# A change to a kernel

A Trainium2 kernel in raw Bass. Each change is traced through the code before it is run; then its result is given, and at the end why.

## The inputs

From the reference program:

~~~python
kernel_name = 'mk_conv_preact_d2_conv_nchw512_r4_75d9f8'
~~~

The reference program's inputs, by name, type and shape:

~~~text
x: float32 [32, 128, 28, 28]
L0_conv_weight: float32 [128, 128, 3, 3]
L0_conv_bias: float32 [128]
L0_conv_mask_weight: float32 [128]
L0_conv_filter: float32 [128, 1]
L1_conv_ln_w: float32 [128]
L1_conv_ln_b: float32 [128]
L1_conv_q_w: float32 [128, 128]
L1_conv_k_w: float32 [128, 128]
L1_conv_v_w: float32 [128, 128]
L1_conv_o_w: float32 [128, 128]
L1_conv_W1: float32 [8, 16, 16]
L1_conv_b1: float32 [8, 1, 16]
L1_conv_ttt_ln_w: float32 [8, 16]
L1_conv_ttt_ln_b: float32 [8, 16]
L1_conv_lr_w: float32 [8, 1, 128]
L1_conv_lr_b: float32 [8, 1, 1]
L1_conv_tok_idx_delta: float32 [16]
L1_conv_post_w: float32 [128]
L1_conv_post_b: float32 [128]
~~~

## The kernel

This version passes the check below. Parts that the changes do not touch are left out, as marked.

~~~python
from contextlib import ExitStack
import numpy as np
import concourse.bass as bass
from concourse import mybir
ALU = mybir.AluOpType
ACT = mybir.ActivationFunctionType
AX = mybir.AxisListType
F32 = mybir.dt.float32
F16 = mybir.dt.float16
B, C, H, W = 32, 128, 28, 28
HW = H * W
PH, PW = H + 2, W + 2
GN_CH = 4
NH, HD, CS = 8, 16, 16
GB = 8
NG = B // GB
NCH = HW // CS
NSLOT = NCH * NG
TURN = 2
ROWS = 14
HALF = ROWS * W
# ... lines 22 to 25 left out
PROJ = 3 * C + NH
V_BIAS, V_MW, V_FILT, V_LNW, V_LNB, V_PW, V_PB = range(7)
NVEC = 7
R_G, R_B, R_LRB, R_DELTA = 0, C, 2 * C, 2 * C + NH
NROW = 2 * C + NH + CS
class Steps:
    def __init__(self, sem, names):
        self.sem, self.names = sem, names.split()
    def count(self, name, slot, back=0):
        k = len(self.names)
        if isinstance(slot, tuple):
            reg, mul, add = slot
            return reg * (mul * k) + ((add - back) * k + self.names.index(name) + 1)
        return (slot - back) * k + self.names.index(name) + 1
class Step:
    def __init__(self, sem):
        self.sem = sem
    def count(self, slot, back=0):
        if isinstance(slot, tuple):
# ... lines 45 to 50 stand in the diff
    return (slot[0], slot[1], slot[2] + d) if isinstance(slot, tuple) else slot + d
def phase(slot, m):
    return (slot[2] if isinstance(slot, tuple) else slot) % m
def exists(slot, n):
    return isinstance(slot, tuple) or 0 <= slot < n
def program(nc, x, convw, vecs, wqkvl, wo, rows, w1b1, gmat, ramp, ident, causal, blk, invtok, rope, out):
    ctx = ExitStack()
    with ctx:
        def sb(name, shape, dt=F32):
            return ctx.enter_context(nc.sbuf_tensor(name, shape, dt))
        def sem(name):
            return ctx.enter_context(nc.semaphore(name))
        def steps(name, names):
            return Steps(sem(name), names)
        def step(name):
            return Step(sem(name + "_done"))
        xres = sb("xres", [C, B, HW])
# ... lines 68 to 74 left out
        ident16 = sb("ident16", [128, 128], F16)
        blk_s = sb("blk_s", [128, 128])
        blk16 = sb("blk16", [128, 128], F16)
        causal_s = sb("causal_s", [128, CS])
        invtok_s = sb("invtok_s", [128, CS])
        rope_s = sb("rope_s", [128, 2, NCH, HD])
# ... lines 81 to 83 left out
        mv1 = sb("mv1", [C, 2, 2])
        mean_off = sb("mean_off", [C, B])
        cmb = sb("cmb", [C, B])
        gstd = sb("gstd", [C, B])
        gscale = sb("gscale", [C, B])
        gshift = sb("gshift", [C, B])
# ... lines 90 to 97 stand in the diff
        pad = (qt[:, :, :, :, :, :].rearrange("p a b c d e -> p (a b c d e)")[:, 0:4 * PH * PW]
               .rearrange("c (a k i j) -> c a k i j", a=2, k=2, j=PW))
        rc = sb("rc", [C, 2, H])
        rcw = sb("rcw", [C, 2, H])
        cen = sb("cen", [C, 8])
        ab = sb("ab", [C, 2, 2, H])
        wb = sb("wb", [128, NG, 2 * C])
        wb16 = sb("wb16", [128, NG, 2, 2 * C], F16)
        wmean = sb("wmean", [128, 2 * NH])
        tok = sb("tok", [128, CS])
        cmask = sb("cmask", [128, CS])
        fold = sb("fold", [128, CS])
        fold16 = sb("fold16", [128, CS], F16)
        nlnb = sb("nlnb", [128, C])
        ones = sb("ones", [1, 128])
        nlrb = sb("nlrb", [128, NH])
        g2 = sb("g2", [128, C])
        econst = sb("econst", [128, NH])
# ... lines 116 to 118 left out
        lst = sb("lst", [128, 2, 6])
        lmv = sb("lmv", [128, 2, 5])
        rope_a = sb("rope_a", [128, 2, 2 * C])
        rope_b = sb("rope_b", [128, 2, 2 * C])
        qk = sb("qk", [128, 4, 2 * C])
        u = sb("u", [128, 4, C])
# ... lines 125 to 133 stand in the diff
        m16 = sb("m16", [128, 2, 2, NH, 128], F16)
        xm = (m16[:, :, :, :, :].rearrange("p a b c d -> p (a b c d)").bitcast(F32)[:, 0:2 * HW]
              .rearrange("p (a n) -> p a n", a=2))
        zsq = sb("zsq", [128, C])
        zs = sb("zs", [128, 5, NH])
        xh = sb("xh", [128, C])
        xg = sb("xg", [128, C])
        gp = sb("gp", [128, 2, C])
        m12 = sb("m12", [128, 2, NH])
# ... lines 143 to 145 left out
        gr16 = sb("gr16", [128, 2, C], F16)
        osq = sb("osq", [128, C])
        osm = sb("osm", [128, 3, NH])
# ... lines 149 to 159 left out
        p_proj, p_norm, p_kt, p_qt, p_m = bank("p_proj"), bank("p_norm"), bank("p_kt", F16), bank("p_qt", F16), bank("p_m")
        p_z = [bank("p_z0"), bank("p_z1")]
        p_out = bank("p_out")
        p_conv = [[p_proj, p_norm], [p_m, p_z[0]]]
        p_gn = p_z[1]
        s_x = sem("x_loaded")
        s_first = [sem(f"x_pair_{k}_loaded") for k in range(GB // 2)]
        s_small = sem("tables_loaded")
        s_convw = sem("conv_weights_loaded")
# ... lines 169 to 174 stand in the diff
        gn_p = steps("group_norm_means", "mean var")
        gn_s = steps("group_norm_root", "root")
        cv_g = steps("image_normalised", "gx bias")
        cv_s = steps("conv_scalar", "relu high")
        cv_v = steps("conv_mask_vector", "rows cols weigh moment total floor inv ratio magic round dist absd row_part col_part masked")
        cv_p = steps("conv_pool", "mask lo")
# ... lines 181 to 193 left out
        ln_affine_done = step("ln_affine")
        project_done = step("project")
        rope_cos_done = step("rope_cos")
        rope_sin_lo_done = step("rope_sin_lo")
        rope_sin_hi_done = step("rope_sin_hi")
        rate_logit_done = step("rate_logit")
# ... lines 200 to 207 stand in the diff
        target_done = step("target")
        qk_high_done = step("qk_high")
        k_transposed_done = [step("k_transposed_0"), step("k_transposed_1")]
        q_transposed_done = [step("q_transposed_0"), step("q_transposed_1")]
        q_compact_done = step("q_compact")
        k_dot_q_done = step("k_dot_q")
# ... lines 214 to 222 left out
        state_grad_done = step("state_grad")
# ... lines 224 to 254 left out
        o_add_done = step("o_add")
# ... lines 256 to 264 left out
        def img(b):
            return b[0] * b[1] + b[2] if isinstance(b, tuple) else b
        def group_of(b):
            return (b[0], 1, 0) if isinstance(b, tuple) else b // GB
        def first_of_next(b):
            return b[0] * GB + GB if isinstance(b, tuple) else (b // GB + 1) * GB
        def next_group_image(b, k):
            return (b[0], GB, GB + k) if isinstance(b, tuple) else (b // GB + 1) * GB + k
        def one(n):
            return bass.ds(n, 1)
        def image_of(b):
            return xres[:, one(img(b)), :].rearrange("c o n -> c (o n)")
        s_apart = {}
        def apart(eng):
            if str(eng.engine) not in s_apart:
                s_apart[str(eng.engine)] = sem(f"waits_carried_{len(s_apart)}")
            eng.sem_inc(s_apart[str(eng.engine)], 1)
        def heads(ap):
            return ap.rearrange("p (h d) -> p h d", d=HD)
# ... lines 284 to 289 stand in the diff
            g = phase(slot, NG)
            if isinstance(slot, tuple):
                start = slot[0] * (TURN * CS) + (slot[2] // NG) * CS
            else:
                start = (slot // NG) * CS
            return xres[:, g * GB:(g + 1) * GB, bass.ds(start, CS)]
        LEAD, LAST = 4, 3
        def guard(step):
            return lambda s, *h: step(s, *h) if exists(s, NSLOT) else None
        def over_slots(eng, body):
            for s in range(-LEAD, TURN * NG):
                body(s)
            with eng.Fori(1, (NCH - 1) // TURN) as n:
                for g in range(TURN * NG):
                    body((n, TURN * NG, g))
            for s in range(NG * (NCH - 1), NSLOT + LAST):
                body(s)
        def over_images(eng, body):
            for b in range(GB):
                body(b, False)
            with eng.Fori(1, NG - 1) as q:
                for i in range(GB):
                    body((q, GB, i), False)
            for b in range(GB * (NG - 1), B):
                body(b, True)
        @block.sync
        def _(sp):
            for dst, src in ((vec, vecs), (gmat_s, gmat), (ramp_s, ramp)):
                sp.dma_start(dst[:, :], src).then_inc(s_small, 16)
            for k in range(GB // 2):
                sp.dma_start(xres[:, 2 * k:2 * k + 2, :], x[2 * k:2 * k + 2].rearrange("b c n -> c b n")).then_inc(s_first[k], 16)
            sp.dma_start(convw_s[:, :, :], convw.rearrange("c (t o) -> c t o", t=9)).then_inc(s_convw, 16)
            sp.wait_ge(s_small, FIRST_TABLES)
            for dst, src in ((row[:, :], rows), (wo_s[:, :], wo), (wqkvl_s[:, :], wqkvl), (ident_s[:, :], ident),
                             (blk_s[:, :], blk), (causal_s[:, :], causal), (invtok_s[:, :], invtok),
                             (rope_s[:, :, :, :], rope.rearrange("p (a n d) -> p a n d", a=2, d=HD)),
                             (w1b1_s[:, :, :], w1b1.rearrange("p (a c) -> p a c", a=2))):
                sp.dma_start(dst, src).then_inc(s_small, 16)
            for q in range(1, NG):
                if q > 1:
# ... lines 330 to 341 stand in the diff
            pool.memset(pad[:, :, :, :, :], 0.0).then_inc(s_pad, 1)
            pool.memset(eps_s[:, 0:1], 1e-5).then_inc(s_pad, 1)
            pool.memset(eps_s[:, 1:2], 1e-6).then_inc(s_pad, 1)
            pool.memset(eps_s[:, 2:3], 1e-6 * STATE_SCALE * STATE_SCALE).then_inc(s_pad, 1)
            pool.memset(econst[:, :], float(np.e)).then_inc(s_pad, 1)
            pool.memset(ones[:, :], 1.0).then_inc(s_pad, 1)
            def mask_sum(b):
                pool.wait_ge(cv_v.sem, cv_v.count("col_part", b))
                a = ab[:, phase(b, 2), 0, :].rearrange("p (i o) -> p i o", o=1).to_broadcast([C, H, W])
                c = ab[:, phase(b, 2), 1, :].rearrange("p (o j) -> p o j", o=1).to_broadcast([C, H, W])
                pool.tensor_tensor(mk[:, :].rearrange("p (i j) -> p i j", j=W), a, c, ALU.add).then_inc(cv_p.sem, 1)
            def relu_low(b):
                p = phase(b, 2)
# ... lines 355 to 360 stand in the diff
            def image(b, last):
                if exists(later(b, 2), B):
                    mask_sum(later(b, 2))
                    relu_low(later(b, 2))
            over_images(pool, image)
            @guard
# ... lines 367 to 373 left out
            def w_low(s):
                g = phase(s, 4)
                pool.wait_ge(w_high_done.sem, w_high_done.count(s))
                pool.tensor_tensor(wb16[:, g, 1, :], wb[:, g, :], wb16[:, g, 0, :], ALU.subtract).then_inc(w_low_done.sem, 1)
            @guard
            def q_bias(s):
# ... lines 380 to 382 left out
                pool.tensor_tensor(oqb[:, :], qk[:, phase(s, 4), 0:C], row[:, R_B:R_B + C], ALU.add).then_inc(q_bias_done.sem, 1)
# ... lines 384 to 388 left out
            def g_hat(s):
                pool.wait_ge(g_scaled_done.sem, g_scaled_done.count(s))
                pool.wait_ge(target_done.sem, target_done.count(s))
                pool.tensor_tensor(gp[:, 0, :], xg[:, :], u[:, phase(s, 4), :], ALU.add).then_inc(g_hat_done.sem, 1)
# ... lines 393 to 397 left out
            def g_both(s):
                pool.wait_ge(g_centre_done.sem, g_centre_done.count(s))
                pool.wait_ge(g_along_done.sem, g_along_done.count(s))
                pool.tensor_tensor(ge[:, 1, :], ge[:, 0, :], xm2[:, :], ALU.subtract).then_inc(g_both_done.sem, 1)
# ... lines 402 to 406 left out
            def o_sum_q(s):
# ... lines 408 to 410 left out
                pool.tensor_tensor(oo[:, :], ozg[:, :], oqb[:, :], ALU.add).then_inc(o_sum_q_done.sem, 1)
            @guard
            def rope_sum(s):
                pool.wait_ge(rope_sin_hi_done.sem, rope_sin_hi_done.count(s))
                if reaches(s, 4):
                    pool.wait_ge(q_bias_done.sem, q_bias_done.count(s, 4))
                if reaches(s, 4):
                    pool.wait_ge(qk_high_done.sem, qk_high_done.count(s, 4))
                pool.tensor_tensor(qk[:, phase(s, 4), :], rope_a[:, phase(s, 2), :], rope_b[:, phase(s, 2), :],
                                   ALU.add).then_inc(rope_sum_done.sem, 1)
            @guard
# ... lines 422 to 430 stand in the diff
                pool.tensor_tensor(lrt[:, phase(s, 2), 1, :], econst[:, :], lrt[:, phase(s, 2), 0, :],
                                   ALU.pow).then_inc(rate_exp_done.sem, 1)
            @guard
            def m_low(s):
                pool.wait_ge(m_high_done.sem, m_high_done.count(s))
                pool.wait_ge(m_mask_done.sem, m_mask_done.count(s))
                pool.tensor_tensor(mc16[:, phase(s, 2), 1, :], m32[:, :], mc16[:, phase(s, 2), 0, :],
                                   ALU.subtract).then_inc(m_low_done.sem, 1)
            @guard
            def xs_scale(s):
                g, p = phase(s, NG), phase(s, 2)
                dst = xs[:, p, :].rearrange("p (b t) -> p b t", t=CS)
                if not isinstance(s, tuple) and s == 0:
                    pool.wait_ge(gn_v.sem, gn_v.count("shift", NG))
# ... lines 445 to 447 left out
                pool.tensor_tensor(dst, chunk(s), gscale[:, g * GB:(g + 1) * GB].rearrange(
                    "p (b o) -> p b o", o=1).to_broadcast([C, GB, CS]), ALU.mult).then_inc(xs_scale_done.sem, 1)
            @guard
            def xs_shift(s):
                g, p = phase(s, NG), phase(s, 2)
                dst = xs[:, p, :].rearrange("p (b t) -> p b t", t=CS)
                pool.wait_ge(xs_scale_done.sem, xs_scale_done.count(s))
                pool.tensor_tensor(dst, dst, gshift[:, g * GB:(g + 1) * GB].rearrange(
                    "p (b o) -> p b o", o=1).to_broadcast([C, GB, CS]), ALU.add).then_inc(xs_shift_done.sem, 1)
            def slot(s):
# ... lines 458 to 472 left out
            over_slots(pool, slot)
        @block.scalar
        def _(act):
# ... lines 476 to 493 left out
            def relu(b):
# ... lines 495 to 499 left out
                act.activation(pad[:, phase(b, 2), 0, 1:H + 1, 1:W + 1],
                               xm[:, phase(b, 2), :].rearrange("p (i j) -> p i j", j=W), ACT.Copy).then_inc(cv_s.sem, 1)
            gn_root(0, 0, GB)
# ... lines 503 to 510 left out
            act.activation(convw16[:, 0, :, :], convw_s[:, :, :], ACT.Copy, scale=CONV_SCALE).then_inc(cw.sem, 1)
            relu(0)
            relu(1)
            def image(b, last):
                i = phase(b, GB)
# ... lines 516 to 518 left out
                    normalise(later(b, 3))
                    add_bias(later(b, 3))
                if i == 4 and not last:
                    gn_root(later(group_of(b), 1), first_of_next(b), GB)
                if exists(later(b, 2), B):
                    relu(later(b, 2))
# ... lines 525 to 530 stand in the diff
                act.wait_ge(w_step_done.sem, w_step_done.count(s))
                if reaches(s, 1):
                    act.wait_ge(o_sum_done.sem, o_sum_done.count(s, 1))
                act.activation(osq[:, :], p_z[phase(s, 2)][:, C:2 * C], ACT.Square).then_inc(o_square_done.sem, 1)
            @guard
            def z_square(s):
# ... lines 537 to 539 left out
            def o_root(s):
                act.wait_ge(o_sum_done.sem, o_sum_done.count(s))
                act.activation(osm[:, 1, :], osm[:, 0, :], ACT.Sqrt, bias=eps_s[:, 2:3], scale=1.0 / HD).then_inc(o_root_done.sem, 1)
            @guard
            def z_root(s):
                act.wait_ge(z_sum_done.sem, z_sum_done.count(s))
                act.activation(zs[:, 1, :], zs[:, 0, :], ACT.Sqrt, bias=eps_s[:, 2:3], scale=1.0 / HD).then_inc(z_root_done.sem, 1)
            @guard
            def w_high(s):
                act.wait_ge(w_step_done.sem, w_step_done.count(s))
                act.activation(wb16[:, phase(s, 4), 0, :], wb[:, phase(s, 4), :], ACT.Copy).then_inc(w_high_done.sem, 1)
            @guard
            def kt_copy(s, h):
# ... lines 553 to 555 left out
                act.activation(kt[:, phase(s, 2), h, :, :, :].rearrange("p a b c -> p (a b c)"), p_kt[:, :],
                               ACT.Copy).then_inc(kt_copy_done[h].sem, 1)
            @guard
            def qt_copy(s, h):
                act.wait_ge(q_transposed_done[h].sem, q_transposed_done[h].count(s))
                if reaches(s, 2):
                    act.wait_ge(state_out_done.sem, state_out_done.count(s, 2))
                act.activation(qt[:, phase(s, 2), h, :, :, :].rearrange("p a b c -> p (a b c)"), p_qt[:, :],
                               ACT.Copy).then_inc(qt_copy_done[h].sem, 1)
            @guard
# ... lines 566 to 574 stand in the diff
                if reaches(s, 2):
                    act.wait_ge(k_dot_q_done.sem, k_dot_q_done.count(s, 2))
                act.activation(qc[:, phase(s, 2), :, :, :].rearrange("p a h t -> p (a h t)"), p_m[:, C:3 * C],
                               ACT.Copy).then_inc(qc_copy_done.sem, 1)
            @guard
            def post_affine(s):
# ... lines 581 to 589 left out
            def g_high(s):
                act.wait_ge(g_rated_done.sem, g_rated_done.count(s))
                if reaches(s, 1):
                    act.wait_ge(state_grad_done.sem, state_grad_done.count(s, 1))
                act.activation(gr16[:, 0, :], gr[:, :], ACT.Copy).then_inc(g_high_done.sem, 1)
# ... lines 595 to 614 left out
            def m_high(s):
# ... lines 616 to 620 left out
                act.activation(mc16[:, phase(s, 2), 0, :], m32[:, :], ACT.Copy).then_inc(m_high_done.sem, 1)
            @guard
            def m_blocks_rest(s):
                act.wait_ge(m_low_done.sem, m_low_done.count(s))
                act.wait_ge(m_high_done.sem, m_high_done.count(s))
                if reaches(s, 2):
                    act.wait_ge(state_grad_done.sem, state_grad_done.count(s, 2))
                for b in range(M_SPLIT, GB):
                    last = act.activation(
                        m16[:, phase(s, 2), :, :, :].rearrange("p a h (b d) -> p (a h) b d", d=CS)[:, :, b, :],
                        mc16[:, phase(s, 2), :, :].rearrange("p a (h d) -> p (a h) d", d=CS), ACT.Copy,
                        scale=blk_s[:, b * CS:b * CS + 1])
# ... lines 633 to 640 left out
            def slot(s):
# ... lines 642 to 650 left out
                ln_root(later(s, 3))
                w_high(later(s, -3))
                post_norm(later(s, -3))
                g_high(later(s, -1))
                ln_norm(later(s, 3))
                z_square(s)
# ... lines 657 to 662 stand in the diff
        @block.vector
        def _(dve):
            def stats_half(b, h):
                if reaches(b, 1):
                    dve.wait_ge(bn1.sem, bn1.count("aggr", b, 1))
                apart(dve)
# ... lines 669 to 678 left out
            def gn_centre(i, first, n):
                cols = bass.ds(first, n)
                dve.wait_ge(gn_p.sem, gn_p.count("mean", i))
                dve.tensor_tensor(mean_off[:, cols], stat(first, n, 0), p_gn[:, 0:n], ALU.subtract).then_inc(gn_v.sem, 1)
                dve.wait_ge(gn_v.sem, gn_v.count("off", i))
                dve.tensor_tensor(cmb[:, cols], mean_off[:, cols], mean_off[:, cols], ALU.mult).then_inc(gn_v.sem, 1)
                dve.wait_ge(gn_v.sem, gn_v.count("sq", i))
                dve.tensor_tensor(cmb[:, cols], cmb[:, cols], stat(first, n, 1), ALU.add).then_inc(gn_v.sem, 1)
            def gn_scale(i, first, n):
                cols = bass.ds(first, n)
                dve.wait_ge(gn_s.sem, gn_s.count("root", i))
                apart(dve)
                dve.reciprocal(gscale[:, cols], gstd[:, cols]).then_inc(gn_v.sem, 1)
                dve.wait_ge(gn_v.sem, gn_v.count("scale", i))
                dve.scalar_tensor_tensor(out=gshift[:, cols], in0=p_gn[:, 0:n], scalar=-1.0, in1=gscale[:, cols],
# ... lines 694 to 697 left out
            def mask_sums(b):
# ... lines 699 to 702 left out
                dve.tensor_reduce(rc[:, 0, :], img2, AX.X, ALU.add).then_inc(cv_v.sem, 1)
                dve.tensor_reduce(rc[:, 1, :], img2.rearrange("c i j -> c j i"), AX.X, ALU.add).then_inc(cv_v.sem, 1)
            @when_image
            def mask_weigh(b):
                dve.wait_ge(cv_v.sem, cv_v.count("cols", b))
# ... lines 708 to 710 left out
            def mask_moment(b):
                dve.wait_ge(cv_v.sem, cv_v.count("weigh", b))
                dve.tensor_reduce(cen[:, 0:2], rcw[:, :, :], AX.X, ALU.add).then_inc(cv_v.sem, 1)
                dve.tensor_reduce(cen[:, 2:3], rc[:, 0, :], AX.X, ALU.add).then_inc(cv_v.sem, 1)
# ... lines 715 to 727 left out
            def mask_magic(b):
                dve.wait_ge(cv_v.sem, cv_v.count("ratio", b))
                dve.tensor_scalar(cen[:, 0:2], cen[:, 5:7], float(H), ROUND, ALU.min, ALU.add).then_inc(cv_v.sem, 1)
            @when_image
            def mask_round(b):
                dve.wait_ge(cv_v.sem, cv_v.count("magic", b))
                dve.tensor_scalar(cen[:, 5:7], cen[:, 0:2], ROUND, None, ALU.subtract).then_inc(cv_v.sem, 1)
            @when_image
            def mask_dist(b):
# ... lines 737 to 739 left out
                dve.tensor_tensor(ab[:, phase(b, 2), :, :], ramp_s[:, :].rearrange("c (a i) -> c a i", a=2),
                                  cen[:, 5:7].rearrange("c (a o) -> c a o", o=1).to_broadcast([C, 2, H]),
                                  ALU.subtract).then_inc(cv_v.sem, 1)
# ... lines 743 to 749 left out
            def mask_parts(b):
                p = phase(b, 2)
                dve.wait_ge(cv_v.sem, cv_v.count("absd", b))
                dve.tensor_scalar(ab[:, p, 0, :], ab[:, p, 0, :], mwn[:, 0:1], 1.0, ALU.mult, ALU.add).then_inc(cv_v.sem, 1)
# ... lines 754 to 762 left out
            def add_conv(b, h):
                dve.wait_ge(cv_t.sem, cv_t.count(f"half{h}", b))
                part = image_of(b)[:, h * HALF:(h + 1) * HALF]
                dve.scalar_tensor_tensor(out=part, in0=p_conv[phase(b, 2)][h][:, 0:HALF],
                                         scalar=1.0 / CONV_SCALE, in1=part,
                                         op0=ALU.mult, op1=ALU.add).then_inc(ev_v.sem, 1)
# ... lines 769 to 789 left out
            for b in range(GB):
# ... lines 791 to 796 left out
            gn_centre(0, 0, GB)
            gn_scale(0, 0, GB)
# ... lines 799 to 812 left out
            dve.scalar_tensor_tensor(out=convw16[:, 1, :, :], in0=convw_s[:, :, :], scalar=CONV_SCALE,
                                     in1=convw16[:, 0, :, :], op0=ALU.mult, op1=ALU.subtract).then_inc(cw.sem, 1)
# ... lines 815 to 820 left out
            prepared(dve.tensor_copy(ident16[:, :], ident_s[:, :]))
            prepared(dve.tensor_copy(blk16[:, :], blk_s[:, :]))
            prepared(dve.tensor_tensor(tok[:, :], invtok_s[:, :], row[:, R_DELTA:R_DELTA + CS], ALU.add))
            prepared(dve.tensor_scalar(tok[:, :], tok[:, :], 0.0, None, ALU.max))
            prepared(dve.tensor_tensor(cmask[:, :], causal_s[:, :], tok[:, :], ALU.mult))
            prepared(dve.tensor_reduce(fold[:, :], ident_s[:, :].rearrange("p (b t) -> p t b", t=CS), AX.X, ALU.add))
            prepared(dve.tensor_copy(fold16[:, :], fold[:, :]))
            prepared(dve.tensor_scalar(nlnb[:, :], row[:, R_B:R_B + C], -1.0, None, ALU.mult))
            prepared(dve.tensor_scalar(nlrb[:, :], row[:, R_LRB:R_LRB + NH], -1.0, None, ALU.mult))
            prepared(dve.tensor_tensor(g2[:, :], row[:, R_G:R_G + C], row[:, R_G:R_G + C], ALU.mult))
            w1f = w1b1_s[:, :, :].rearrange("p a c -> p (a c)")
            prepared(dve.tensor_reduce(wmean[:, :], heads(w1f), AX.X, ALU.add))
            prepared(dve.tensor_scalar(wmean[:, :], wmean[:, :], 1.0 / HD, None, ALU.mult))
            prepared(dve.tensor_tensor(heads(w1f), heads(w1f), over_dims(wmean[:, :]), ALU.subtract))
            for g in range(NG):
                prepared(dve.tensor_scalar(wb[:, g, :], w1f, STATE_SCALE, None, ALU.mult))
            prepared(dve.tensor_copy(wb16[:, :, 0, :], wb[:, :, :]))
            prepared(dve.tensor_tensor(wb16[:, :, 1, :], wb[:, :, :], wb16[:, :, 0, :], ALU.subtract))
            assert done[0] == N_PREP
            def image(b, last):
                i = phase(b, GB)
# ... lines 842 to 845 left out
                if ahead and i == 0:
                    dve.wait_ge(s_x, b[0] * 16 + 16 if isinstance(b, tuple) else (b // GB + 1) * 16)
# ... lines 848 to 874 left out
                if turn:
                    gn_centre(later(group_of(b), 1), first_of_next(b), GB)
# ... lines 877 to 883 left out
                if turn:
                    gn_scale(later(group_of(b), 1), first_of_next(b), GB)
            over_images(dve, image)
            sum_half(B - 1, 0)
            sum_half(B - 1, 1)
            sum_image(B - 1)
# ... lines 890 to 895 stand in the diff
                                         part.rearrange("p a (h o d) -> p (a h) o d", o=1, d=HD)
                                         .to_broadcast([128, 2 * NH, n, HD]),
# ... lines 898 to 920 stand in the diff
                dve.tensor_reduce(osm[:, 0, :], heads(osq[:, :]), AX.X, ALU.add).then_inc(o_sum_done.sem, 1)
            @guard
            def z_sum(s):
                dve.wait_ge(z_square_done.sem, z_square_done.count(s))
                dve.tensor_reduce(zs[:, 0, :], heads(zsq[:, :]), AX.X, ALU.add).then_inc(z_sum_done.sem, 1)
            @guard
# ... lines 927 to 930 left out
            def o_hat(s):
                dve.wait_ge(o_inverse_done.sem, o_inverse_done.count(s))
                dve.tensor_tensor(heads(ozh[:, :]), heads(p_z[phase(s, 2)][:, C:2 * C]), over_dims(osm[:, 2, :]),
# ... lines 934 to 939 left out
            def z_hat(s):
                dve.wait_ge(z_inverse_done.sem, z_inverse_done.count(s))
                dve.tensor_tensor(heads(xh[:, :]), heads(p_z[phase(s, 2)][:, 0:C]), over_dims(zs[:, 2, :]),
# ... lines 943 to 949 left out
            def rope_cos(s):
                p = phase(s, 2)
                n = one(chunk_no(s))
                a16 = p_proj[:, 0:2 * C].rearrange("p (h d) -> p h d", d=HD)
                cos = rope_s[:, 0, n, :].to_broadcast([128, 2 * NH, HD])
# ... lines 955 to 957 left out
                dve.tensor_tensor(heads(rope_a[:, p, :]), a16, cos, ALU.mult).then_inc(rope_cos_done.sem, 1)
            @guard
            def rope_sin_lo(s):
                p = phase(s, 2)
                n = one(chunk_no(s))
                a16 = p_proj[:, 0:2 * C].rearrange("p (h d) -> p h d", d=HD)
                dve.wait_ge(project_done.sem, project_done.count(s))
                lo, other = 0, 8
                dve.tensor_tensor(heads(rope_b[:, p, :])[:, :, lo:lo + 8], a16[:, :, other:other + 8],
                                  rope_s[:, 1, n, lo:lo + 8].to_broadcast([128, 2 * NH, 8]),
                                  ALU.mult).then_inc(rope_sin_lo_done.sem, 1)
            @guard
            def rope_sin_hi(s):
                p = phase(s, 2)
                n = one(chunk_no(s))
                a16 = p_proj[:, 0:2 * C].rearrange("p (h d) -> p h d", d=HD)
                lo, other = 8, 0
                dve.tensor_tensor(heads(rope_b[:, p, :])[:, :, lo:lo + 8], a16[:, :, other:other + 8],
                                  rope_s[:, 1, n, lo:lo + 8].to_broadcast([128, 2 * NH, 8]),
                                  ALU.mult).then_inc(rope_sin_hi_done.sem, 1)
            @guard
            def rate_logit(s):
# ... lines 980 to 982 left out
                dve.tensor_tensor(lrt[:, p, 0, :], nlrb[:, :], p_proj[:, 3 * C:PROJ], ALU.subtract).then_inc(rate_logit_done.sem, 1)
            @guard
            def g_means(s):
                dve.wait_ge(g_dot_done.sem, g_dot_done.count(s))
                dve.tensor_reduce(m12[:, 0:2, :].rearrange("p a h -> p (a h)"),
                                  heads(gp[:, :, :].rearrange("p a c -> p (a c)")), AX.X, ALU.add).then_inc(g_means_done.sem, 1)
# ... lines 989 to 1001 left out
            def g_along(s):
                dve.wait_ge(g_means_done.sem, g_means_done.count(s))
                dve.scalar_tensor_tensor(out=heads(xm2[:, :]), in0=heads(xh[:, :]), scalar=1.0 / HD,
                                         in1=over_dims(m12[:, 1, :]), op0=ALU.mult, op1=ALU.mult).then_inc(g_along_done.sem, 1)
            @guard
            def g_centre(s):
                dve.wait_ge(g_means_done.sem, g_means_done.count(s))
                dve.scalar_tensor_tensor(out=heads(ge[:, 0, :]), in0=over_dims(m12[:, 0, :]), scalar=-1.0 / HD,
                                         in1=heads(gp[:, 0, :]), op0=ALU.mult, op1=ALU.add).then_inc(g_centre_done.sem, 1)
            @guard
            def g_rated(s):
                dve.wait_ge(g_both_done.sem, g_both_done.count(s))
                dve.wait_ge(z_rate_done.sem, z_rate_done.count(s))
                dve.tensor_tensor(heads(gr[:, :]), heads(ge[:, 1, :]), over_dims(zs[:, 3, :]), ALU.mult).then_inc(g_rated_done.sem, 1)
            @guard
            def k_minus_v(s):
# ... lines 1018 to 1020 left out
                dve.tensor_tensor(ut[:, phase(s, 2), :], qk[:, phase(s, 4), C:2 * C], p_proj[:, 2 * C:3 * C],
                                  ALU.subtract).then_inc(k_minus_v_done.sem, 1)
# ... lines 1023 to 1033 left out
            def g_low(s):
                dve.wait_ge(g_high_done.sem, g_high_done.count(s))
                dve.wait_ge(g_rated_done.sem, g_rated_done.count(s))
                dve.tensor_tensor(gr16[:, 1, :], gr[:, :], gr16[:, 0, :], ALU.subtract).then_inc(g_low_done.sem, 1)
# ... lines 1038 to 1049 left out
            def m_mask(s):
# ... lines 1051 to 1053 left out
                dve.scalar_tensor_tensor(out=m32[:, :].rearrange("p (a c) -> p a c", c=CS),
                                         in0=p_m[:, 0:C].rearrange("p (a c) -> p a c", c=CS), scalar=1.0,
                                         in1=cmask[:, :].rearrange("p (o c) -> p o c", o=1).to_broadcast([128, NH, CS]),
                                         op0=ALU.add, op1=ALU.mult).then_inc(m_mask_done.sem, 1)
            @guard
            def rate_sum(s):
                p = phase(s, 2)
                dve.wait_ge(rate_exp_done.sem, rate_exp_done.count(s))
                dve.tensor_scalar(lrt[:, p, 2, :], lrt[:, p, 1, :], 1.0, -HD / STATE_SCALE ** 2, ALU.add,
# ... lines 1063 to 1078 left out
            def o_add(s):
                dve.wait_ge(out_project_done.sem, out_project_done.count(s))
                dve.tensor_tensor(chunk(s), p_out[:, 128:256].rearrange("p (b t) -> p b t", t=CS), chunk(s),
                                  ALU.add).then_inc(o_add_done.sem, 1)
            @guard
            def m_blocks(s):
                dve.wait_ge(m_low_done.sem, m_low_done.count(s))
                dve.wait_ge(m_high_done.sem, m_high_done.count(s))
                if reaches(s, 2):
                    dve.wait_ge(state_grad_done.sem, state_grad_done.count(s, 2))
                spread(m16[:, phase(s, 2), :, :, :], mc16[:, phase(s, 2), :, :], M_SPLIT).then_inc(m_blocks_done.sem, 1)
            def slot(s):
# ... lines 1091 to 1102 left out
                post_inverse(later(s, -2))
                o_add(later(s, -3))
                post_offset(later(s, -2))
                ln_inverse(later(s, 4))
                g_rated(s)
                ln_offset(later(s, 4))
# ... lines 1109 to 1115 stand in the diff
                z_hat(later(s, 1))
# ... lines 1117 to 1123 stand in the diff
            over_slots(dve, slot)
        @block.tensor
        def _(pe):
            def gn_mean(i, first, n):
                pe.matmul(p_gn[:, 0:n], gmat_s[:, :], mv[:, bass.ds(first, n), 0:1].rearrange("c n o -> c (n o)"),
                          start=True, stop=True).then_inc(gn_p.sem, 1)
# ... lines 1130 to 1134 left out
            def conv(b, h):
# ... lines 1136 to 1140 left out
                for t in range(9):
                    r, c = h * ROWS + t // 3, t % 3
                    for j, (w, a) in enumerate(HL):
                        mm = pe.matmul(p_conv[p][h][:, 0:HALF].rearrange("o (i j) -> o i j", j=W), convw16[:, w, t, :],
                                       pad[:, p, a, r:r + ROWS, c:c + W], start=(t == 0 and j == 0), stop=(t == 8 and j == 2))
                mm.then_inc(cv_t.sem, 1)
            pe.wait_ge(s_small, FIRST_TABLES)
            pe.wait_ge(bn1.sem, bn1.count("aggr", GB - 1))
            gn_mean(0, 0, GB)
            gn_var(0, 0, GB)
            pe.wait_ge(cw.sem, cw.count("low", 0))
            pe.wait_ge(s_pad, 6)
            def image(b, last):
                turn = phase(b, GB) == 4 and not last
                conv(b, 0)
                if turn:
                    pe.wait_ge(bn1.sem, bn1.count("aggr", next_group_image(b, GB - 1)))
                    gn_mean(later(group_of(b), 1), first_of_next(b), GB)
                conv(b, 1)
                if turn:
                    gn_var(later(group_of(b), 1), first_of_next(b), GB)
            over_images(pe, image)
            pe.wait_ge(ev_v.sem, ev_v.count("aggr", B - 1))
            gn_mean(NG, 0, B)
            gn_var(NG, 0, B)
            pe.wait_ge(s_prep, N_PREP)
            @guard
            def state_grad(s):
                p = phase(s, 2)
                z = p_z[p]
                pe.wait_ge(g_low_done.sem, g_low_done.count(s))
                pe.wait_ge(m_blocks_done.sem, m_blocks_done.count(s))
                pe.wait_ge(m_blocks_rest_done.sem, m_blocks_rest_done.count(s))
                for base, op, g in ((C, None, 0), (2 * C, kb, 0)):
# ... lines 1175 to 1181 stand in the diff
                    mm = pe.matmul(z[:, 3 * C:4 * C], blk16[:, :], gr16[:, c, :], start=False, stop=(c == 1),
                                   skip_group_check=True)
                mm.then_inc(state_grad_done.sem, 1)
            @guard
            def state_out(s):
                pe.wait_ge(qt_copy_done[1].sem, qt_copy_done[1].count(s))
# ... lines 1188 to 1193 left out
                for a in range(2):
                    bias = wb16[:, g, a, C:2 * C].rearrange("p (o c) -> p o c", o=1).to_broadcast([128, 2, C])
                    pe.matmul(z[:, 0:2 * C].rearrange("p (o c) -> p o c", o=2), ident16[:, :], bias,
                              start=(a == 0), stop=False, skip_group_check=True)
                for base, op in ((0, kt), (C, qt)):
                    for h in range(NH):
                        cols = slice(base + h * HD, base + (h + 1) * HD)
                        for j, (a, c) in enumerate(HL):
                            mm = pe.matmul(z[:, cols], op[:, p, h // 4, a, h % 4, :], wb16[:, g, c, h * HD:(h + 1) * HD],
                                           start=False, stop=(j == 2), skip_group_check=True)
                mm.then_inc(state_out_done.sem, 1)
# ... lines 1205 to 1214 left out
                          skip_group_check=True).then_inc(project_done.sem, 1)
            @guard
            def to_tokens(s):
                pe.wait_ge(xs_shift_done.sem, xs_shift_done.count(s))
                if reaches(s, 1):
                    pe.wait_ge(ln_affine_done.sem, ln_affine_done.count(s, 1))
# ... lines 1221 to 1243 stand in the diff
                pe.wait_ge(post_norm_done.sem, post_norm_done.count(s))
                if reaches(s, 1):
                    pe.wait_ge(o_add_done.sem, o_add_done.count(s, 1))
# ... lines 1247 to 1259 stand in the diff
                pe.wait_ge(post_affine_done.sem, post_affine_done.count(s))
                pe.matmul(p_out[:, 128:256], wo_s[:, :], onT[:, :], start=True, stop=True).then_inc(out_project_done.sem, 1)
            @guard
            def k_dot_q(s):
                p = phase(s, 2)
                pe.wait_ge(qc_copy_done.sem, qc_copy_done.count(s))
                pe.wait_ge(kt_copy_done[0].sem, kt_copy_done[0].count(s))
                pe.wait_ge(kt_copy_done[1].sem, kt_copy_done[1].count(s))
                for h in range(NH):
                    for j, (a, c) in enumerate(HL):
                        mm = pe.matmul(p_m[:, h * CS:(h + 1) * CS], kt[:, p, h // 4, a, h % 4, :], qc[:, p, c, h, :],
                                       start=(j == 0), stop=(j == 2))
                mm.then_inc(k_dot_q_done.sem, 1)
# ... lines 1273 to 1276 left out
            def slot(s):
# ... lines 1278 to 1290 left out
            over_slots(pe, slot)
def _tables():
# ... lines 1293 to 1297 left out
    blk = (p[:, None] // CS == p[None, :] // CS).astype(f)
    causal = (p[:, None] % CS <= np.arange(CS)[None, :]).astype(f)
    invtok = np.tile(f(1) / np.arange(1, CS + 1, dtype=f), (128, 1))
    inv = (f(1) / f(10000.0) ** (np.arange(0, HD, 2, dtype=f) / f(HD))).astype(f)
    pos = (np.arange(NCH)[None, :] * CS + (p % CS)[:, None]).astype(f)
# ... lines 1303 to 1306 left out
def kernel(**inputs):
# ... lines 1308 to 1312 left out
    arrays = {
# ... lines 1314 to 1317 left out
        "wqkvl": np.concatenate([a[L1 + "q_w"], a[L1 + "k_w"], a[L1 + "v_w"], a[L1 + "lr_w"].reshape(NH, C)], 0).T,
        "wo": a[L1 + "o_w"].T,
        "rows": np.concatenate([everywhere(a[L1 + n]) for n in ("ttt_ln_w", "ttt_ln_b", "lr_b", "tok_idx_delta")], 1),
        "w1b1": np.concatenate([np.tile(a[L1 + "W1"].transpose(1, 0, 2).reshape(HD, C), (GB, 1)),
# ... lines 1322 to 1325 left out
    order = ["x", "convw", "vecs", "wqkvl", "wo", "rows", "w1b1", "gmat", "ramp", "ident", "causal", "blk", "invtok", "rope"]
# ... lines 1327 to 1335 left out
~~~

## The check

Each version is built for the chip and then run in the instruction-level simulator with its race detector on. The run must end, and the outputs must be finite and agree with the reference within bounds. A version can fail by a data race, a semaphore race, a deadlock, NaN or inf, wrong values, a read of memory that it has not written, or a refusal by the build. The simulator fills memory that was never written with NaN and refuses most reads of bytes that still belong to an earlier tile.

## Change 1, to the kernel above

~~~diff
--- before.py
+++ after.py
@@ -45,6 +45,17 @@
             reg, mul, add = slot
             return reg * mul + (add - back + 1)
         return slot - back + 1
+class Arrive:
+    def __init__(self, sems, each):
+        self.sems, self.each = sems, each
+    def sem_of(self, slot):
+        return self.sems[phase(slot, len(self.sems))]
+    def count(self, slot, back=0):
+        n = len(self.sems)
+        if isinstance(slot, tuple):
+            reg, mul, add = slot
+            return reg * (mul // n * self.each) + ((add - back) // n + 1) * self.each
+        return ((slot - back) // n + 1) * self.each
 def reaches(slot, back):
     return isinstance(slot, tuple) or slot - back >= 0
 def later(slot, d):
@@ -90,8 +101,8 @@
         mwn = sb("mwn", [C, 1])
         convw_s = sb("convw_s", [C, 9, C])
         convw16 = sb("convw16", [C, 2, 9, C], F16)
-        kb = sb("kb", [128, 4, 2, NH, 128], F16)
-        early = kb[:, :, :, :, :].rearrange("p a b c d -> p (a b c d)").bitcast(F32)
+        kb = sb("kb", [128, 4, NH, GB, HD, 2], F16)
+        early = kb[:, :, :, :, :, :].rearrange("p a b c d e -> p (a b c d e)").bitcast(F32)
         gx = early[:, 0:4 * HW].rearrange("p (a n) -> p a n", a=4)
         mk = early[:, 4 * HW:5 * HW]
         qt = sb("qt", [128, 2, 2, 2, 4, 128], F16)
@@ -125,9 +136,9 @@
         ut = sb("ut", [128, 2, C])
         lrt = sb("lrt", [128, 2, 4, NH])
         lr = sb("lr", [128, 4, NH])
-        hl16 = sb("hl16", [128, 2, 2, 2, C], F16)
+        hl16 = sb("hl16", [128, 2, 2, NH, HD, 2], F16)
         kt = sb("kt", [128, 2, 2, 2, 4, 128], F16)
-        qb = sb("qb", [128, 2, 2, NH, 128], F16)
+        qb = sb("qb", [128, 2, NH, GB, HD, 2], F16)
         m32 = sb("m32", [128, C])
         mc16 = sb("mc16", [128, 2, 2, C], F16)
         qc = sb("qc", [128, 2, 2, NH, CS], F16)
@@ -169,6 +180,7 @@
         s_out = sem("out_stored")
         s_prep = sem("tables_prepared")
         s_mwn = sem("mask_weight_prepared")
+        s_zero = sem("blocks_zeroed")
         s_pad = sem("pad_zeroed")
         bn1 = steps("image_stats", "half0 half1 image aggr")
         gn_v = steps("group_norm_vector", "off sq var scale shift")
@@ -200,8 +212,8 @@
         k_minus_v_done = step("k_minus_v")
         rate_sum_done = step("rate_sum")
         rate_done = step("rate")
-        k_blocks_done = step("k_blocks")
-        q_blocks_done = step("q_blocks")
+        k_blocks_done = Arrive([sem(f"k_blocks_{n}_landed") for n in range(4)], 16 * GB)
+        q_blocks_done = Arrive([sem(f"q_blocks_{n}_landed") for n in range(2)], 16 * GB)
         rope_sum_done = step("rope_sum")
         qk_low_done = step("qk_low")
         rate_exp_done = step("rate_exp")
@@ -284,6 +296,10 @@
         def over_dims(ap):
             n = ap.shape[1]
             return ap.rearrange("p (h o) -> p h o", o=1).to_broadcast([128, n, HD])
+        def split(slot, a):
+            return hl16[:, phase(slot, 2), :, :, :, a].rearrange("p k h d -> p (k h) d")
+        def block_of(buf, n, h, a):
+            return buf[:, n, h, :, :, a].rearrange("p b d -> p (b d)")
         def chunk_no(slot):
             return slot[0] * TURN + slot[2] // NG if isinstance(slot, tuple) else slot // NG
         def chunk(slot):
@@ -330,12 +346,26 @@
                     sp.wait_ge(s_x, 16 * (q - 1))
                 sp.dma_start(xres[:, q * GB:(q + 1) * GB, :],
                              x[q * GB:(q + 1) * GB].rearrange("b c n -> c b n")).then_inc(s_x, 16)
-            ends = list(range(8, NCH - 1, 8)) + [NCH - 3, NCH - 1, NCH]
-            ends = sorted(set(ends))
-            for k, end in enumerate(ends):
-                sp.wait_ge(o_add_done.sem, o_add_done.count(NG * end - 1))
-                cols = slice((ends[k - 1] if k else 0) * CS, end * CS)
-                sp.dma_start(out[:, :, cols].rearrange("b c n -> c b n"), xres[:, :, cols]).then_inc(s_out, 16)
+            ends = sorted(set(list(range(8, NCH - 1, 8)) + [NCH - 3, NCH - 1, NCH]))
+            at = {NG * end + 2 * LEAD: (start, end) for start, end in zip([0] + ends, ends)}
+            sp.wait_ge(s_zero, 2)
+            def k_blocks(s):
+                sp.wait_ge(qk_low_done.sem, qk_low_done.count(s))
+                sp.wait_ge(qk_high_done.sem, qk_high_done.count(s))
+                if reaches(s, 4):
+                    sp.wait_ge(state_grad_done.sem, state_grad_done.count(s, 4))
+                for b in range(GB):
+                    rows = slice(b * CS, (b + 1) * CS)
+                    sp.dma_start(kb[rows, phase(s, 4), :, b, :, :], hl16[rows, phase(s, 2), 1, :, :, :]).then_inc(
+                        k_blocks_done.sem_of(s), 16)
+            for s in range(NSLOT + 2 * LEAD + 1):
+                if s < NSLOT:
+                    k_blocks(s)
+                if s in at:
+                    start, end = at[s]
+                    sp.wait_ge(o_add_done.sem, o_add_done.count(NG * end - 1))
+                    cols = slice(start * CS, end * CS)
+                    sp.dma_start(out[:, :, cols].rearrange("b c n -> c b n"), xres[:, :, cols]).then_inc(s_out, 16)
             sp.wait_ge(s_out, 16 * len(ends))
         @block.gpsimd
         def _(pool):
@@ -355,6 +385,7 @@
                 pool.wait_ge(cv_s.sem, cv_s.count("high", b))
                 pool.tensor_tensor(pad[:, p, 1, 1:H + 1, 1:W + 1], xm[:, p, :].rearrange("p (i j) -> p i j", j=W),
                                    pad[:, p, 0, 1:H + 1, 1:W + 1], ALU.subtract).then_inc(cv_p.sem, 1)
+            pool.memset(qb[:, :, :, :, :, :], 0.0).then_inc(s_zero, 1)
             for b in range(2):
                 mask_sum(b)
                 relu_low(b)
@@ -422,9 +453,7 @@
             def qk_low(s):
                 pool.wait_ge(qk_high_done.sem, qk_high_done.count(s))
                 pool.wait_ge(rope_sum_done.sem, rope_sum_done.count(s))
-                pool.tensor_tensor(hl16[:, phase(s, 2), :, 1, :],
-                                   qk[:, phase(s, 4), :].rearrange("p (a c) -> p a c", a=2),
-                                   hl16[:, phase(s, 2), :, 0, :], ALU.subtract).then_inc(qk_low_done.sem, 1)
+                pool.tensor_tensor(split(s, 1), heads(qk[:, phase(s, 4), :]), split(s, 0), ALU.subtract).then_inc(qk_low_done.sem, 1)
             @guard
             def rate_exp(s):
                 pool.wait_ge(rate_logit_done.sem, rate_logit_done.count(s))
@@ -525,6 +554,7 @@
             over_images(act, image)
             gn_root(NG, 0, B)
             act.wait_ge(s_prep, N_PREP)
+            act.wait_ge(s_zero, 2)
             @guard
             def o_square(s):
                 act.wait_ge(state_grad_done.sem, state_grad_done.count(s))
@@ -566,9 +596,20 @@
             def qk_high(s):
                 act.wait_ge(rope_sum_done.sem, rope_sum_done.count(s))
                 if reaches(s, 2):
-                    act.wait_ge(q_blocks_done.sem, q_blocks_done.count(s, 2))
-                act.activation(hl16[:, phase(s, 2), :, 0, :],
-                               qk[:, phase(s, 4), :].rearrange("p (a c) -> p a c", a=2), ACT.Copy).then_inc(qk_high_done.sem, 1)
+                    act.wait_ge(q_blocks_done.sem_of(later(s, -2)), q_blocks_done.count(s, 2))
+                    act.wait_ge(k_blocks_done.sem_of(later(s, -2)), k_blocks_done.count(s, 2))
+                act.activation(split(s, 0), heads(qk[:, phase(s, 4), :]), ACT.Copy).then_inc(qk_high_done.sem, 1)
+            @guard
+            def q_blocks(s):
+                act.wait_ge(qk_low_done.sem, qk_low_done.count(s))
+                act.wait_ge(qk_high_done.sem, qk_high_done.count(s))
+                if reaches(s, 2):
+                    act.wait_ge(q_transposed_done[1].sem, q_transposed_done[1].count(s, 2))
+                    act.wait_ge(q_compact_done.sem, q_compact_done.count(s, 2))
+                for b in range(GB):
+                    rows = slice(b * CS, (b + 1) * CS)
+                    act.dma_start(qb[rows, phase(s, 2), :, b, :, :], hl16[rows, phase(s, 2), 0, :, :, :]).then_inc(
+                        q_blocks_done.sem_of(s), 16)
             @guard
             def qc_copy(s):
                 act.wait_ge(q_compact_done.sem, q_compact_done.count(s))
@@ -657,6 +698,7 @@
                 kt_copy(later(s, 1), 0)
                 z_root(s)
                 m_high(s)
+                q_blocks(later(s, 2))
                 post_affine(later(s, -3))
                 ln_affine(later(s, 3))
             over_slots(act, slot)
@@ -890,6 +932,7 @@
             sum_kept(B - 1)
             dve.wait_ge(ev_v.sem, ev_v.count("aggr", B - 1))
             gn_centre(NG, 0, B)
+            dve.memset(early, 0.0).then_inc(s_zero, 1)
             gn_scale(NG, 0, B)
             def spread(dst, part, n=GB):
                 return dve.tensor_tensor(dst.rearrange("p a h (b d) -> p (a h) b d", d=HD)[:, :, 0:n, :],
@@ -898,23 +941,11 @@
                                          blk16[:, 0:n * HD].rearrange("p (o b d) -> p o b d", o=1, d=HD)
                                          .to_broadcast([128, 2 * NH, n, HD]), ALU.mult)
             @guard
-            def k_blocks(s):
-                dve.wait_ge(qk_low_done.sem, qk_low_done.count(s))
-                dve.wait_ge(qk_high_done.sem, qk_high_done.count(s))
-                if reaches(s, 4):
-                    dve.wait_ge(state_grad_done.sem, state_grad_done.count(s, 4))
-                spread(kb[:, phase(s, 4), :, :, :], hl16[:, phase(s, 2), 1, :, :]).then_inc(k_blocks_done.sem, 1)
-            @guard
             def w_step(s):
                 g = phase(s, 4)
                 dve.wait_ge(state_grad_done.sem, state_grad_done.count(s))
                 dve.scalar_tensor_tensor(out=wb[:, g, :], in0=p_z[phase(s, 2)][:, 2 * C:4 * C], scalar=tok[:, CS - 1:CS],
                                          in1=wb[:, g, :], op0=ALU.mult, op1=ALU.add).then_inc(w_step_done.sem, 1)
-            @guard
-            def q_blocks(s):
-                if reaches(s, 2):
-                    dve.wait_ge(q_transposed_done[1].sem, q_transposed_done[1].count(s, 2))
-                spread(qb[:, phase(s, 2), :, :, :], hl16[:, phase(s, 2), 0, :, :]).then_inc(q_blocks_done.sem, 1)
             @guard
             def o_sum(s):
                 dve.wait_ge(o_square_done.sem, o_square_done.count(s))
@@ -1109,7 +1140,6 @@
                 m_blocks(s)
                 g_low(s)
                 z_sum(later(s, 1))
-                k_blocks(later(s, 3))
                 z_inverse(later(s, 1))
                 post_stats(later(s, -1))
                 rate_logit(later(s, 3))
@@ -1117,7 +1147,6 @@
                 rate_sum(later(s, 2))
                 rate(later(s, 1))
                 w_step(s)
-                q_blocks(later(s, 3))
                 o_sum(s)
                 rope_sin_lo(later(s, 4))
                 rope_cos(later(s, 4))
@@ -1175,7 +1204,7 @@
                     for h in range(NH):
                         cols = slice(base + h * HD, base + (h + 1) * HD)
                         for j, (a, c) in enumerate(HL):
-                            lhs = m16[:, p, a, h, :] if op is None else kb[:, phase(s, 4), a, h, :]
+                            lhs = m16[:, p, a, h, :] if op is None else block_of(kb, phase(s, 4), h, a)
                             pe.matmul(z[:, cols], lhs, gr16[:, c, h * HD:(h + 1) * HD],
                                       start=False, stop=(j == 2), skip_group_check=True)
                 for c in range(2):
@@ -1221,23 +1250,23 @@
                 pe.transpose(p_norm[:, 0:C], xs[:, phase(s, 2), :], ident_s[:, :]).then_inc(to_tokens_done.sem, 1)
             @guard
             def k_transposed(s, h):
-                pe.wait_ge(k_blocks_done.sem, k_blocks_done.count(s))
+                pe.wait_ge(k_blocks_done.sem_of(s), k_blocks_done.count(s))
                 if reaches(s, 1 - h):
                     pe.wait_ge(kt_copy_done[1 - h].sem, kt_copy_done[1 - h].count(s, 1 - h))
                 for a in range(2):
                     for i in range(4):
                         c = (a * 4 + i) * 128
-                        mm = pe.transpose(p_kt[:, c:c + 128], kb[:, phase(s, 4), a, 4 * h + i, :], ident16[:, :])
+                        mm = pe.transpose(p_kt[:, c:c + 128], block_of(kb, phase(s, 4), 4 * h + i, a), ident16[:, :])
                 mm.then_inc(k_transposed_done[h].sem, 1)
             @guard
             def q_transposed(s, h):
-                pe.wait_ge(q_blocks_done.sem, q_blocks_done.count(s))
+                pe.wait_ge(q_blocks_done.sem_of(s), q_blocks_done.count(s))
                 if reaches(s, 1 - h):
                     pe.wait_ge(qt_copy_done[1 - h].sem, qt_copy_done[1 - h].count(s, 1 - h))
                 for a in range(2):
                     for i in range(4):
                         c = (a * 4 + i) * 128
-                        mm = pe.transpose(p_qt[:, c:c + 128], qb[:, phase(s, 2), a, 4 * h + i, :], ident16[:, :])
+                        mm = pe.transpose(p_qt[:, c:c + 128], block_of(qb, phase(s, 2), 4 * h + i, a), ident16[:, :])
                 mm.then_inc(q_transposed_done[h].sem, 1)
             @guard
             def post_to_channels(s):
@@ -1247,13 +1276,13 @@
                 pe.transpose(p_out[:, 0:128], on[:, :], ident_s[:, :]).then_inc(post_to_channels_done.sem, 1)
             @guard
             def q_compact(s):
-                pe.wait_ge(q_blocks_done.sem, q_blocks_done.count(s))
+                pe.wait_ge(q_blocks_done.sem_of(s), q_blocks_done.count(s))
                 if reaches(s, 1):
                     pe.wait_ge(m_mask_done.sem, m_mask_done.count(s, 1))
                 for a in range(2):
                     for h in range(NH):
                         c = C + (a * NH + h) * CS
-                        mm = pe.matmul(p_m[:, c:c + CS], qb[:, phase(s, 2), a, h, :], fold16[:, :], start=True, stop=True)
+                        mm = pe.matmul(p_m[:, c:c + CS], block_of(qb, phase(s, 2), h, a), fold16[:, :], start=True, stop=True)
                 mm.then_inc(q_compact_done.sem, 1)
             @guard
             def out_project(s):
~~~

### Trace

1. Diff in order.
- `Arrive` is a counter over `n` rotating semaphores.
- `kb`, `hl16` and `qb` get new layouts with high/low innermost. `early` views all of `kb`.
- `s_zero` is new. `k_blocks_done` has 4 semaphores and `q_blocks_done` has 2, at 128 per slot.
- `split` and `block_of` are new views.
- SP issues `k_blocks` DMAs, interleaved with the output stores.
- Pool zeroes `qb`. `qk_low` and `qk_high` use `split`.
- ACT waits for `s_zero` and issues `q_blocks(later(s, 2))`.
- DVE zeroes `early` and loses both block producers.
- PE reads through `block_of` and waits on `sem_of(s)`.

2. Sizes. Old `kb` held 4·2·8·128 = 8192 fp16; new is 4·8·8·16·2 = 8192. `qb` is 4096 in both and `hl16` 1024 in both. `early` is 4096 fp32 words. `gx` ends at 3136 and `mk` at 3920, both inside. SBUF does not grow.

3. Is the view arithmetic right? In `split`, k steps 256, h steps 32 and d steps 2. Since 8·32 = 256, `(k h)` merges to 16 groups of 16, the shape of `heads(qk[...])`. In `block_of`, b steps 32 and d steps 2, with 16·2 = 32, so `(b d)` is 128 elements at step 2. The DMA for b = 3 takes partitions 48..63 and fills `kb[48:64, n, h, 3, :, :]`, 32 contiguous fp16 for each of 8 heads, from `hl16[48:64, p, 1, h, :, :]`. That is the block diagonal the old `blk16` product made. Index 1 is k and 0 is q, as in `qk` columns C..2C and 0..C. Partitions come from dim 0 only, which is what the Trainium skill's DMA rules require.

4. Who writes the off-diagonal zeros? Pool's `pool.memset(qb...)` and DVE's `dve.memset(early, 0.0)` each add 1 to `s_zero`. `sp.wait_ge(s_zero, 2)` and `act.wait_ge(s_zero, 2)` stand before the first block DMA. The value 2 needs both increments. PE reads only after a DMA count, so it is ordered behind the zeros as well.

5. Can the DVE memset hit live `gx` or `mk`? It follows `dve.wait_ge(ev_v.sem, ev_v.count("aggr", B - 1))` and `gn_centre`. DVE's "masked" step consumes Pool's last `mk`, and image 31's aggregate needs its convolution and bias. The exact wait that orders `add_conv` behind ACT's bias sits in omitted lines. On the printed dependencies, the last image is finished before the zeroing.

6. `Arrive.count`. NSLOT = 49·4 = 196. For k, slot 0 gives 128 on semaphore 0 and slot 5 gives (5//4+1)·128 = 256 on semaphore 1. In the loop, (n,8,g) with n=1, g=0 and back 2: reg·(2·128) + ((−2)//4+1)·128 = 256 + 0 = 256. Directly, slot 6 gives (6//4+1)·128 = 256, and semaphore (−2)%4 = 2 = 6%4. For q: 4·128·1 + 0 = 512, directly (6//2+1)·128 = 512. The last k slot, 195, gives 49·128 = 6272.

7. Can a wait be filled by a later round? The Trainium skill's DMA page warns that two DMAs in flight on one semaphore can satisfy a partial target. Here eight DMAs share one, but every wait is for the full 128 of the round. The next k round, s+4, waits `state_grad_done.count(s, 4)`. `state_grad(s)` needs `m_blocks`, hence `m_mask`, `k_dot_q`, `kt_copy` and `k_transposed(s)`, which already waited for round s. The next q round needs `qk_low(s+2)`, behind `qk_high(s+2)`, which waits for q and k round s in full. PE's readers of `qb` are covered by `q_transposed_done[1]` and `q_compact_done` at s−2. The rounds cannot mix.

8. `hl16` reuse: slot s+2 writes the same phase. `qk_high` waits both DMA sets of s−2, and `qk_low` waits `qk_high`. Both producers of each DMA are waited for explicitly, including ACT on its own `qk_high`. `kb` reuse after four slots waits for `state_grad`.

9. Does SP stall? Store for end=8 sits at s = 32+8 = 40, after `k_blocks(40)`, waiting for `o_add(31)`, which DVE runs in its slot 34. Blocks up to 40 are already queued, so nothing needed by slot 31 is behind the store. The final key is 196+8 = 204 and `range(205)` reaches it; 192 and 200 are reached too. All stores are issued and `s_out` completes.

10. Does ACT deadlock? In ACT slot s, `q_blocks(s+2)` follows `z_square(s)`, `z_root(s)` and `m_high(s)`. `z_square(s)` rests on `state_out(s)`, which waits for `qt_copy_done[1]`, hence `q_transposed[1](s)`. `m_high(s)` rests on `m_mask`, hence `q_compact(s)`. Both WAR waits are met already. The position of `qk_high` is in the omitted head of the slot. A bound follows: DVE slot s does `z_sum(s+1)` before `rope_cos(s+4)`, and `z_sum(s+1)` needs ACT slot s+1 past its head. So an offset of 3 would already have hung the passing version; the offset is at most 2. Then `qk_high(s+2)` waits for q round s, issued in ACT slot s−2.

11. Do ACT or PE consume q too early? The old producer of `q_blocks(s+2)` was DVE slot s−1, after `z_sum(s)`, hence after ACT slot s's `z_square`. A head-of-slot consumer of round s+2 would have hung before. The new issue point is only `kt_copy`, `z_root` and `m_high` later. `kt_copy(s+1, 0)` needs k round s+1 from SP, independent of q round s+2. PE's order between `q_transposed` and `k_dot_q` is omitted; an unfavourable order there is the remaining deadlock chance, as is Pool's omitted order before `qk_low`.

12. Legality. Cast-free fp16 DMAs from SP and ACT are HWDGE-legal. Each has 16·8 = 128 runs, far below 65,535. PE operands are SBUF fp16 with step 2, and `ident16` matches. The `qb` memset is given a six-dim slice; its free part is contiguous and foldable to one run. The Trainium skill names a 4-D operand layout, so this relies on folding, which the printed code does not show; a residual build risk.

13. Weighing: no race, count or value fault was found. The riskiest new accesses are the DMA overwrite of `qb` while PE reads and the overwrite of `hl16` while either DMA set reads, closed by the `q_compact_done`, `q_transposed_done[1]` and paired `sem_of(later(s, -2))` waits. The forecast is a pass, with a hang from omitted slot order as the leading alternative.

Verdict before the run: it passes the check (chance of passing: 79 in 100).

### Result

The version passed the check. It also gave the right result on a Trainium2 chip.

## Why change 1 passed

A near version deadlocked:

~~~text
DeadlockException: Deadlock detected!
simulate(): machine quiescent with 9 timeline(s) still parked — deadlock:
  Core 0: DVE waits for PE, PE waits for SP, SP waits for DVE.
  The program has branches, so an instruction said to be still to come may never run.
  Core 0: DVE is stuck at I-8171 (EventSemaphore, just before kernel.py:1085): k_dot_q_done (Sem158) is 35 and must be >= 36. PE I-12347 (Matmult, kernel.py:1299) adds 1 on each pass of its loop, and PE is stuck in that loop at I-12734; 10 more instructions would add to it.
[cut]
~~~

From that version to this one:

~~~diff
--- before.py
+++ after.py
@@ -348,5 +348,5 @@
                              x[q * GB:(q + 1) * GB].rearrange("b c n -> c b n")).then_inc(s_x, 16)
             ends = sorted(set(list(range(8, NCH - 1, 8)) + [NCH - 3, NCH - 1, NCH]))
-            at = {NG * end + LAST: (start, end) for start, end in zip([0] + ends, ends)}
+            at = {NG * end + 2 * LEAD: (start, end) for start, end in zip([0] + ends, ends)}
             sp.wait_ge(s_zero, 2)
             def k_blocks(s):
@@ -359,5 +359,5 @@
                     sp.dma_start(kb[rows, phase(s, 4), :, b, :, :], hl16[rows, phase(s, 2), 1, :, :, :]).then_inc(
                         k_blocks_done.sem_of(s), 16)
-            for s in range(NSLOT + 2 * LAST):
+            for s in range(NSLOT + 2 * LEAD + 1):
                 if s < NSLOT:
                     k_blocks(s)
~~~

The weak point is SP, one in-order stream that now carries both the `k_blocks` DMAs and the output stores. A store waits for `o_add_done.count(NG * end - 1)`. If it stands too early, it blocks the k DMAs that PE needs before DVE can reach that `o_add`.

The near version placed the first store at 4·8 + 3 = 35, so SP had passed only `k_blocks(0)` to `k_blocks(35)` before waiting for `o_add(31)`. DVE runs that add in its slot 34, through `o_add(later(s, -3))`. The message has DVE stuck with `k_dot_q_done` at 35, needing 36, which is slot 35's product. PE waits for SP, likely in `k_transposed` for slot 36, whose DMAs sit behind the store. SP waits for DVE, which closes the cycle.

`at = {NG * end + 2 * LEAD: ...}` moves the store to 40, behind `k_blocks(40)`. `k_blocks(40)` itself waits for `state_grad(36)`, which needs `m_blocks(36)` from DVE's slot 36, and DVE runs `o_add(31)` earlier, in slot 34. The first store's wait is therefore already met when SP reaches it. `range(NSLOT + 2 * LEAD + 1)` is 205 and reaches the last key, 4·49 + 8 = 204. With the old bound of 202 that store would be skipped and the `s_out` wait never met (not run).

The rule comes from the code and the message: a wait in a stream holds everything issued after it.

The trace in hindsight. The forecast was right. Step 9 decided it, with correct keys 40, 192, 200 and 204. Its statement "nothing needed by slot 31 is behind the store" is true but does not show that the store is safe. The store needs DVE to reach `o_add(31)` in slot 34, and the message shows that this takes slot 35's `k_dot_q`. Blocks up to 35 would have passed step 9's test, yet that version deadlocked; the margin to test was block 36 and later.

Steps 5, 10, 11 and part of 7 rest on left-out lines. Step 13 called buffer reuse the riskiest new access and did not name SP's order. The pass settles the doubts on slot order in steps 10 and 11 and on the `memset` operand in step 12; the chip run also gave the right result.

To carry over. When block DMAs join an in-order queue that also holds waiting stores, find the engine slot where each awaited step runs and everything that engine needs before it, then check that the queue has issued all of that ahead of the store. Check too that the loop bound reaches the last store's key.
